# A change to a kernel

A Trainium2 kernel in raw Bass. Each change is traced through the code before it is run; then its result is given, and at the end why.

## The inputs

From the reference program:

~~~python
kernel_name = 'mk_seq_preln_d2_jaxref_r4_c357a1'
~~~

The reference program's inputs, by name, type and shape:

~~~text
L0_attn_x: float32 [4, 1024, 256]
L0_attn_Wp: float32 [256, 256]
L0_attn_bp: float32 [256]
L0_attn_Wq: float32 [256, 256]
L0_attn_bq: float32 [256]
L0_attn_Wk: float32 [256, 256]
L0_attn_bk: float32 [256]
L0_attn_Wv: float32 [256, 256]
L0_attn_bv: float32 [256]
L0_attn_Wo: float32 [256, 256]
L0_attn_bo: float32 [256]
L0_ffn_router_w: float32 [256, 8]
L0_ffn_router_b: float32 [8]
L0_ffn_expert_up: float32 [8, 1024, 256]
L0_ffn_expert_down: float32 [8, 256, 1024]
L1_attn_Wq: float32 [1024, 256]
L1_attn_Wk: float32 [1024, 256]
L1_attn_Wv: float32 [1024, 256]
L1_attn_Wa: float32 [1024, 256]
L1_attn_ba: float32 [1024]
L1_attn_Wb: float32 [16, 256]
L1_attn_bb: float32 [16]
L1_attn_Wg: float32 [16, 256]
L1_attn_bg: float32 [16]
L1_attn_WaR: float32 [1024, 256]
L1_attn_baR: float32 [1024]
L1_attn_Wo: float32 [256, 1024]
L1_attn_ln_w: float32 [256]
L1_attn_ln_b: float32 [256]
L1_ffn_w_gate: float32 [704, 256]
L1_ffn_w_up: float32 [704, 256]
L1_ffn_w_down: float32 [256, 704]
~~~

## The kernel

This version passes the check below. Parts that the changes do not touch are left out, as marked.

~~~python
from contextlib import ExitStack
import numpy as np
import concourse.bass as bass
from concourse import mybir
ALU = mybir.AluOpType
ACT = mybir.ActivationFunctionType
F32 = mybir.dt.float32
BF16 = mybir.dt.bfloat16
U32 = mybir.dt.uint32
AX = mybir.AxisListType.X
P = 128
D = 256
KD = D // P
LN_EPS = 1e-5
class Chain:
    def __init__(self, eng, sem, per_trip=0):
        self.eng, self.sem, self.base, self.per_trip, self.n, self.trip = eng, sem, 0, per_trip, 0, None
    def enter(self, trip, per_trip):
        self.base += self.n
        self.n, self.trip, self.per_trip = 0, trip, per_trip
    def leave(self, trips):
        assert self.n == self.per_trip, (self.n, self.per_trip)
        self.base += trips * self.per_trip
        self.n, self.trip = 0, None
    def link(self, ins, apart=False):
        self.n += 1
        ins.then_inc(self.sem, 1)
        at = self.base + self.n
        at = at if self.trip is None else self.trip * self.per_trip + at
        if apart and self.trip is not None:
            wait_apart(self.eng, self.sem, at)
        else:
            self.eng.wait_ge(self.sem, at)
def wait_apart(eng, sem, at):
    eng.wait_ge(sem, at)
    eng.nop(nofuse=True)
class Scope:
    def __init__(self, nc, stack, tag):
        self.nc, self.stack, self.tag = nc, stack, tag
    def sb(self, name, shape, dt=F32):
        return self.stack.enter_context(self.nc.sbuf_tensor(f"{self.tag}_{name}", shape, dt))
    def psum(self, name, cols=512):
        return self.stack.enter_context(self.nc.psum_tensor(f"{self.tag}_{name}", [P, cols], F32))
    def sem(self, name):
        return self.stack.enter_context(self.nc.semaphore(f"{self.tag}_{name}"))
def rows(ap2, n):
    return ap2.partition_broadcast(P)
def local_attention(nc, x_in, consts, w, x_out, B, S, H):
    DH = D // H
    NT = S // P
    SW = S + 2
    TRIPS = NT * B // 2
    UN = 4
    TRIPS2 = NT * B // UN
    scale = DH ** -0.5
    with ExitStack() as stack:
        m = Scope(nc, stack, "la")
        ident = m.sb("ident", [P, P])
        mhalf = m.sb("mhalf", [P, 1])
        wp = m.sb("wp", [P, KD, D]); wq = m.sb("wq", [P, KD, D]); wkv = m.sb("wkv", [P, KD, 2 * D]); wo = m.sb("wo", [P, KD, D])
# ... lines 61 to 64 left out
        st = m.sb("st", [P, 2, 6]); mv = m.sb("mv", [P, 2, 2]); ve = m.sb("ve", [P, 2, 1]); rstd = m.sb("rstd", [P, 2, 1])
# ... lines 66 to 68 left out
        av = m.sb("av", [P, 3, D]); osum = m.sb("osum", [P, UN, D]); xb = m.sb("xb", [P, UN, D]); o = m.sb("o", [P, UN, D]); oT = m.sb("oT", [P, UN, KD, P]); y = m.sb("y", [P, UN, D])
        ps_t = [m.psum(f"ps_t{i}") for i in range(2)]
        ps_q = m.psum("ps_q")
        ps_kv = [m.psum(f"ps_kv{i}") for i in range(3)]
        ps_o = [m.psum(f"ps_o{i}") for i in range(2)]
        loaded = m.sem("loaded"); x_loaded = [m.sem(f"x_loaded{i}") for i in range(2)]
        var_ready = m.sem("var_ready"); rstd_ready = m.sem("rstd_ready"); z_ready = m.sem("z_ready")
        zT_psum = m.sem("zT_psum"); zT_ready = m.sem("zT_ready"); xp_psum = m.sem("xp_psum"); xp_ready = m.sem("xp_ready")
        halo_ready = m.sem("halo_ready"); win_ready = m.sem("win_ready"); qkv_psum = m.sem("qkv_psum"); kv_used = m.sem("kv_used")
        kv_copied = m.sem("kv_copied"); dve_chain = m.sem("dve_chain"); xb_ready = m.sem("xb_ready")
        scored = m.sem("scored"); exp_ready = m.sem("exp_ready"); o_ready = m.sem("o_ready"); oT_psum = m.sem("oT_psum")
        oT_ready = m.sem("oT_ready"); proj_psum = m.sem("proj_psum"); y_ready = m.sem("y_ready"); stored = [m.sem(f"stored{i}") for i in range(UN)]
        x2_loaded = [m.sem(f"x2_loaded{i}") for i in range(UN)]
        LOADS = 11
        xr = x_in.rearrange("b s d -> (b s) d")
        block = stack.enter_context(nc.Block())
        @block.sync
        def _(sp):
            for dst, src in ((ident[:], consts["ident"]), (mhalf[:], consts["mhalf"]),
                             (wp[:], w["WpT"].rearrange("(k p) n -> p k n", p=P)),
                             (wq[:], w["WqT"].rearrange("(k p) n -> p k n", p=P)),
                             (wkv[:], w["WkvT"].rearrange("(k p) n -> p k n", p=P)),
                             (wo[:], w["WoT"].rearrange("(k p) n -> p k n", p=P)),
                             (bp[:], w["bp"]), (bq[:], w["bq"].partition_broadcast(P)), (bk[:], w["bk"].partition_broadcast(P)),
                             (bv[:], w["bv"].partition_broadcast(P)), (bo[:], w["bo"].partition_broadcast(P))):
                sp.dma_start(dst, src).then_inc(loaded, 16)
            with sp.Fori(0, TRIPS) as i:
                for u in range(2):
                    sp.wait_ge(z_ready, i * 2)
                    sp.dma_start(x[:, u, :], xr[bass.ds(i * (2 * P) + u * P, P), :]).then_inc(x_loaded[u], 16)
            sp.wait_ge(xp_ready, KD * NT * B)
            with sp.Fori(0, TRIPS2) as i:
                for u in range(UN):
                    sp.wait_ge(xb_ready, i * UN)
                    sp.dma_start(x[:, u, :], xr[bass.ds(i * (UN * P) + u * P, P), :]).then_inc(x2_loaded[u], 16)
                for u in range(UN):
                    sp.wait_ge(y_ready, i * UN + u + 1)
                    sp.dma_start(x_out[bass.ds(i * (UN * P) + u * P, P), :], y[:, u, :]).then_inc(stored[u], 16)
            for u in range(UN):
                sp.wait_ge(stored[u], 16 * TRIPS2)
        @block.gpsimd
        def _(pool):
            pool.wait_ge(loaded, 16 * LOADS)
            with pool.Fori(0, TRIPS) as i:
                for u in range(2):
                    pool.wait_ge(var_ready, i * 2 + u + 1)
                    nc.gpsimd.tensor_tensor(rstd[:, u, :], ve[:, u, :], mhalf[:], ALU.pow).then_inc(rstd_ready, 1)
        @block.vector
        def _(dve):
            c = Chain(dve, dve_chain)
            dve.wait_ge(loaded, 16 * LOADS)
            with dve.Fori(0, TRIPS) as i:
                c.enter(i, 4)
                for u in range(2):
                    dve.wait_ge(x_loaded[u], i * 16 + 16)
# ... lines 124 to 165 left out
        def _(act):
# ... lines 167 to 188 left out
            def exps(t, u):
                act.wait_ge(scored, t * UN + (u + 1))
                nc.scalar.activation(ex[:], sc[:], ACT.Exp, scale=scale).then_inc(exp_ready, 1)
# ... lines 192 to 204 left out
        def _(pe):
            pe.wait_ge(loaded, 16 * LOADS)
            with pe.Fori(0, TRIPS) as t:
                for u in range(2):
                    n = t * 2 + u
                    pe.wait_ge(z_ready, n + 1)
                    for k in range(KD):
                        ins = nc.tensor.transpose(ps_t[u][:, k * P:(k + 1) * P], z[:, u, k * P:(k + 1) * P], ident[:])
                    ins.then_inc(zT_psum, 1)
                    pe.wait_ge(zT_ready, n + 1)
# ... lines 215 to 220 left out
            pe.wait_ge(xp_ready, KD * NT * B)
# ... lines 222 to 229 left out
            def output(t, u):
                pe.wait_ge(o_ready, t * UN + (u + 1))
                for k in range(KD):
                    ins = nc.tensor.transpose(ps_t[u % 2][:, k * P:(k + 1) * P], o[:, u, k * P:(k + 1) * P], ident[:])
                ins.then_inc(oT_psum, 1)
                pe.wait_ge(oT_ready, t * UN + (u + 1))
                pe.wait_ge(y_ready, t * UN + max(u - 1, 0))
                for k in range(KD):
                    ins = nc.tensor.matmul(ps_o[u % 2][:, 0:D], oT[:, u, k, :], wo[:, k, :], start=(k == 0), stop=(k == KD - 1))
                ins.then_inc(proj_psum, 1)
            with pe.Fori(0, TRIPS2) as t:
# ... lines 241 to 438 stand in the diff
    row = np.arange(P)
    b, s = row // C, row % C
    t = np.arange(C)
    same = b[:, None] == b[None, :]
    upto = same & (s[:, None] <= s[None, :])
    first_half = same & (s[:, None] < C // 2)
    cum = -(upto.astype(np.float32) - first_half.astype(np.float32))
# ... lines 446 to 453 left out
    mask = np.stack([strict_T, strict_T, upto_T, strict], axis=1)
    eye = (s[:, None] == t[None, :]).astype(np.float32)
    return {"cum": cum.astype(np.float32), "ends": ends.reshape(P, 2 * nb), "mask": mask.reshape(P, 4 * C), "eye": eye}
def delta_attention(nc, x_in, consts, w, x_out, B, S, H, DH):
    DI = H * DH
    NHP = H // 2
    NCH = S // C
# ... lines 461 to 466 stand in the diff
        wx = m.sb("wx", [P, KD, 5, DI]); wbg = m.sb("wbg", [P, KD, 2 * H]); wo = m.sb("wo", [P, NHP, D])
        ba = m.sb("ba", [P, 2, DI]); bbg = m.sb("bbg", [P, 2 * H]); lnw = m.sb("lnw", [P, D]); lnb = m.sb("lnb", [P, D])
        x = m.sb("x", [P, D]); z = m.sb("z", [P, D]); xz = m.sb("xz", [P, D]); xn = m.sb("xn", [P, D]); xnT = m.sb("xnT", [P, KD, P])
        st = m.sb("st", [P, 2, 6]); mv = m.sb("mv", [P, 2, 2]); ve = m.sb("ve", [P, 2]); rstd = m.sb("rstd", [P, 2])
        e = m.sb("e", [P, 2, DI])
        sp = m.sb("sp", [P, 2, DI])
        eG = m.sb("eG", [P, 2, DI]); eGn = m.sb("eGn", [P, 2, DI])
# ... lines 474 to 477 left out
        Kprev, Qp, bv, o, oT = e[:, 0], (Qp0, q), sp[:, 1], eG[:, 0], eG[:, 1].rearrange("p (h t) -> p h t", t=P)
        FS = m.sb("FS", [P, NHP, 3, P]); FR = m.sb("FR", [P, NHP, 2, P]); FK = m.sb("FK", [P, 2, NHP, P])
# ... lines 480 to 482 left out
        W = m.sb("W", [P, 2, 2, HG // 2, DH]); U = m.sb("U", [P, 2, 2, HG // 2, B, DH]); r = m.sb("r", [P, 2, HG // 2, DH]); y = m.sb("y", [P, D])
# ... lines 484 to 489 left out
        (loaded, x_loaded, var_ready, rstd_ready, z_ready, xn_ready, xT_psum, xT_ready, proj_psum, a_ready, k_ready, sq_ready, ss_ready, kinv_ready,
# ... lines 491 to 493 left out
         out_psum, out_ready, stored, xz_ready) = [m.sem(n) for n in names]
        per_head = lambda a: a.rearrange("p (h d) -> p h d", d=DH)
        over_head = lambda a, n=H: a.unsqueeze(2).to_broadcast([P, n, DH])
        LEVELS = 5
        HJ = HG // 2
# ... lines 499 to 519 left out
        def _(sp_):
# ... lines 521 to 529 left out
            def load_x(i):
                for b in range(B):
                    sp_.dma_start(x[b * C:(b + 1) * C, :], chunk_rows(x_in, i, b)).then_inc(x_loaded, 16)
# ... lines 533 to 543 left out
        def _(pool):
# ... lines 545 to 578 left out
        def _(dve):
# ... lines 580 to 595 left out
            def powers(i, g, lvl, rec):
                dve.wait_ge(dbl_psum, dbl_at(i, g, lvl, rec))
                out = power_ps[rec]
                if lvl > 0:
                    last = lvl == LEVELS - 1
# ... lines 601 to 703 left out
        def _(act):
# ... lines 705 to 747 left out
        def _(pe):
            mm = nc.tensor.matmul
            apart = lambda sem, at: wait_apart(pe, sem, at)
# ... lines 751 to 753 left out
            def gram(i, g, rec):
                F = (FS, FR)[rec]
                lo = 0 if rec == 0 else 1
                for b, q_, j in heads:
                    f, hp, rw = feat(q_), g * HJ + j, rows_of(b)
                    ins = mm(gram_ps[rw, q_, j, lo * C:3 * C], FK[f, rec, hp, rw], F[f, hp, lo - rec:3 - rec, rw], start=True, stop=True)
                ins.then_inc(gram_psum, 1)
            def double(i, g, lvl, rec):
# ... lines 762 to 766 left out
                for b, q_, j in heads:
                    rw = rows_of(b)
# ... lines 769 to 775 left out
            def state_w(i, g, rec):
# ... lines 777 to 780 left out
                F = (FS, FR)[rec]
                for b, q_, j in heads:
                    f, hp, rw = feat(q_), g * HJ + j, rows_of(b)
# ... lines 784 to 786 left out
            def state_parts(i, g, rec):
                apart(o_ready, i * NG + g)
                for b, q_, j in heads:
                    f, hp, rw = feat(q_), g * HJ + j, rows_of(b)
                    mm(po_ps[rw, q_, 0, j], FS[f, hp, 0, rw], M[f, 0, hp, b, :], start=(j == 0), stop=False, skip_group_check=True)
                for b, q_, j in heads:
                    f, hp, rw = feat(q_), g * HJ + j, rows_of(b)
                    mm(po_ps[rw, q_, 1, j], FS[f, hp, 2, rw], M[f, 0, hp, b, :], start=False, stop=False, skip_group_check=True)
                    mm(po_ps[rw, q_, 1, j], FR[f, hp, 1, rw], M[f, 1, hp, b, :], start=False, stop=False, skip_group_check=True)
            def solve(i, g, rec):
                apart((w_ready, wr_ready)[rec], once(i, g))
                apart(y_ready, y_at(i, g, LEVELS - 1, rec))
                for b, q_, j in heads:
                    rw = rows_of(b)
                    ins = mm(wu_ps[rw, q_, 2 + rec, j], TT[rw, rec, g % 2, q_, j], W[rw, rec, q_, j], start=True, stop=True)
                ins.then_inc((u_psum, ur_psum)[rec], 1)
            def inner_parts(i, g, rec):
                apart((u_ready, ur_ready)[rec], once(i, g))
                for b, q_, j in heads:
                    rw = rows_of(b)
# ... lines 807 to 811 left out
            def state_update(i, g, rec):
                for q_ in range(2):
                    for j in range(HJ):
                        col = (g * HG + 2 * j + q_) * DH
# ... lines 816 to 901 left out
def fp4_feed_forward(nc, x_in, consts, w, x_out, T, I):
    IC = -(-I // P)
    HI = I // 2
    NT = T // P
    UN = 4
    TRIPS = NT // UN
    WIDE = UN * D
    XB = 3
    with ExitStack() as stack:
        m = Scope(nc, stack, "ff")
        ident = m.sb("ident", [P, P]); mhalf = m.sb("mhalf", [P, 1])
        guT = [m.sb(f"guT{j}", [P, KD, I]) for j in range(2)]
        downT = m.sb("downT", [P, IC, D])
        x = m.sb("x", [P, XB, UN, D]); y = m.sb("y", [P, UN, D]); z = m.sb("z", [P, UN, D]); qz = m.sb("qz", [P, UN, D])
        zqT = m.sb("zqT", [P, 2, UN, KD, P])
        st = m.sb("st", [P, UN, 6]); mv = m.sb("mv", [P, UN, 2]); ve = m.sb("ve", [P, UN]); rstd = m.sb("rstd", [P, UN])
# ... lines 918 to 923 left out
        loaded = m.sem("loaded"); w_loaded = [m.sem(f"w_loaded{i}") for i in range(2)]; w_read = m.sem("w_read"); w_quantised = m.sem("w_quantised")
        wT_psum = m.sem("wT_psum"); wT_ready = m.sem("wT_ready"); chain = m.sem("chain")
        x_loaded = [m.sem(f"x_loaded{i}") for i in range(XB)]; var_ready = m.sem("var_ready"); rstd_ready = m.sem("rstd_ready")
        qz_ready = m.sem("qz_ready"); zT_psum = m.sem("zT_psum"); zT_ready = m.sem("zT_ready")
        gu_psum = m.sem("gu_psum"); silu_ready = m.sem("silu_ready"); h_ready = m.sem("h_ready"); qh_ready = m.sem("qh_ready")
        hT_psum = m.sem("hT_psum"); hT_ready = m.sem("hT_ready"); y_psum = m.sem("y_psum"); y_ready = m.sem("y_ready"); stored = [m.sem(f"stored{i}") for i in range(UN)]
# ... lines 930 to 984 left out
            def norm(t):
                b = t % XB
                dve.wait_ge(x_loaded[b], 16 * (t // XB + 1))
                for u in range(UN):
                    ins = nc.vector.bn_stats(st[:, u, :], x[:, b, u, :])
                c.link(ins)
                for u in range(UN):
                    ins = nc.vector.bn_aggr(mv[:, u, :], st[:, u, :])
                c.link(ins)
                nc.vector.tensor_scalar(ve[:], mv[:, :, 1], LN_EPS, None, ALU.add).then_inc(var_ready, 1)
# ... lines 995 to 1048 left out
            def copy_zT(t, p):
                act.wait_ge(zT_psum, t * 2 + p + 1)
                if t >= 2:
                    act.wait_ge(gu_psum, 2 * (t - 1) * UN)
                nc.scalar.copy(zqT[:, t % 2, 2 * p:2 * p + 2].rearrange("p u k t -> p (u k t)"), ps_z[:]).then_inc(zT_ready, 1)
# ... lines 1054 to 1059 left out
            def copy_hT(n):
                act.wait_ge(hT_psum, n + 1)
                if n >= 2:
                    act.wait_ge(y_psum, n - 1)
                nc.scalar.copy(hqT[:, n % 2, 0:4, :], ps_h[0][:].rearrange("p (k t) -> p k t", k=4))
                nc.scalar.copy(hqT[:, n % 2, 4, :], ps_h[1][:, 0:P])
                nc.scalar.copy(hqT[0:I - 5 * P, n % 2, 5, :], ps_h[1][0:I - 5 * P, P:2 * P]).then_inc(hT_ready, 1)
# ... lines 1067 to 1109 left out
            def transpose_h(n):
                pe.wait_ge(qh_ready, n + 1)
                if n >= 1:
                    pe.wait_ge(hT_ready, n)
                for k in range(IC):
                    width = min(P, I - k * P)
                    ins = nc.tensor.transpose(ps_h[k // 4][0:width, (k % 4) * P:(k % 4 + 1) * P], qh[:, n % 2, k * P:k * P + width], ident[:])
                ins.then_inc(hT_psum, 1)
# ... lines 1118 to 1137 left out
_OUT = (4, 1024, 256)
def build(nc, a, out):
    B, S, _ = _OUT
    T = B * S
    streams = [nc.dram_tensor(f"stream{i}", (T, D), F32).ap() for i in range(3)]
    consts = {n: a[n] for n in ("ident", "mhalf", "iota8", "cum", "ends", "mask", "eye")}
# ... lines 1144 to 1176 left out
~~~

## The check

Each version is built for the chip and then run in the instruction-level simulator with its race detector on. The run must end, and the outputs must be finite and agree with the reference within bounds. A version can fail by a data race, a semaphore race, a deadlock, NaN or inf, wrong values, a read of memory that it has not written, or a refusal by the build. The simulator fills memory that was never written with NaN and refuses most reads of bytes that still belong to an earlier tile. The race detector takes semaphore waits and drains, with what follows from them, as order. Queue order serves between TensorE's matmuls and transposes, except in the row-tile case below; on another engine it does not order a compute instruction's write after an earlier compute instruction's read, whatever the distance. It also counts as data races, when nothing orders them, two engines on one PSUM bank and 32-partition quadrant, reads included; two matmuls from different row tiles of one tiling mode into one bank and quadrant; and two Pool instructions in which different Q7 cores both read or both write the same 16 partitions, the cores being counted from each operand's start partition. A wait on an engine's compute instruction covers its earlier compute instructions. Most reads of SBUF or PSUM bytes last written under another tensor's name are refused, padding included.

## Change 1, to the kernel above

~~~diff
--- before.py
+++ after.py
@@ -241,198 +241,360 @@
                 for step, u in ((products, 0), (products, 1), (output, 0), (products, 2), (output, 1), (products, 3), (output, 2), (output, 3)):
                     step(t, u)
 def mixture_of_experts(nc, x_in, consts, w, x_out, T, E, F):
-    TT = 512
-    ST = TT // P
-    TRIPS = T // TT
+    ST = 4
+    TT = ST * P
+    GROUPS = T // TT
+    NT = T // P
     FB = F // P
-    UPS = 3
+    HF = F // 2
+    W = D + 2
+    REGION = T + P
+    DUMP = E * REGION
+    SLOT_TILES = (2 * T - E) // P + E
+    EW = KD * F
+    ZB = 3
     with ExitStack() as stack:
         m = Scope(nc, stack, "moe")
+        slots = nc.dram_tensor("moe_slots", (DUMP + P, W), F32).ap()
+        acc = nc.dram_tensor("moe_acc", (T + P, D), F32).ap()
+        consts["moe_out"] = acc
         ident = m.sb("ident", [P, P]); mhalf = m.sb("mhalf", [P, 1]); iota = m.sb("iota", [P, E])
-        up = m.sb("up", [P, E, KD, F]); down = m.sb("down", [P, E, FB, D])
         rw = m.sb("rw", [P, KD, E]); rb = m.sb("rb", [P, E])
-        acc = m.sb("acc", [P, 2, ST, D]); z = m.sb("z", [P, ST, D]); zT = m.sb("zT", [P, 2, KD, TT])
+        up = m.sb("up", [P, E * EW]); down = m.sb("down", [P, E * FB * D])
+        x = m.sb("x", [P, 2, ST, D]); zx = m.sb("zx", [P, 2, ST, 2, W]); zT = m.sb("zT", [P, KD, TT])
+        tri = m.sb("tri", [P, P]); ones = m.sb("ones", [P, P]); token = m.sb("token", [P, NT], U32); lane = m.sb("lane", [P, 1]); col = m.sb("col", [P, P])
+        base = m.sb("base", [P, E]); step = m.sb("step", [P, T // P]); pad = m.sb("pad", [P, W]); zero = m.sb("zero", [P, D])
         st = m.sb("st", [P, ST, 6]); mv = m.sb("mv", [P, ST, 2]); ve = m.sb("ve", [P, ST]); rstd = m.sb("rstd", [P, ST])
         lg = m.sb("lg", [P, ST, E]); top = m.sb("top", [P, ST, E]); ti = m.sb("ti", [P, ST, E], U32); tf = m.sb("tf", [P, ST, 2])
         lm = m.sb("lm", [P, ST, E]); pe_ = m.sb("pexp", [P, ST, E]); sm = m.sb("sm", [P, ST]); hot = m.sb("hot", [P, 2, ST, E])
-        comb = m.sb("comb", [P, 2, ST, E])
-        hT = [m.sb(f"hT{i}", [P, FB, TT]) for i in range(2)]
-        ps_t = m.psum("ps_t")
-        ps_up = [m.psum(f"ps_up{i}") for i in range(UPS)]
-        ps_dn = [m.psum(f"ps_dn{i}") for i in range(4)]
-        loaded = m.sem("loaded"); w_loaded = [m.sem(f"w_loaded{e}") for e in range(E)]
-        x_loaded = [m.sem(f"x_loaded{b}") for b in range(2)]; var_ready = m.sem("var_ready"); rstd_ready = m.sem("rstd_ready"); z_ready = m.sem("z_ready")
-        zT_psum = m.sem("zT_psum"); zT_ready = m.sem("zT_ready"); logit_psum = m.sem("logit_psum"); shifted = m.sem("shifted")
-        exp_ready = m.sem("exp_ready"); chain = m.sem("chain"); up_psum = m.sem("up_psum"); h_ready = m.sem("h_ready")
-        down_psum = m.sem("down_psum"); added = m.sem("added"); stored = [m.sem(f"stored{b}") for b in range(2)]
+        hsum = m.sb("hsum", [P, 2, ST, E]); before = m.sb("before", [P, 2, ST + 1, E])
+        rank = m.sb("rank", [P, ST, E]); prod = m.sb("prod", [P, 2, ST, E]); pos = m.sb("pos", [P, 2, ST]); idx = m.sb("idx", [P, 2, 2, ST], U32)
+        cnt = m.sb("cnt", [P, E]); more = m.sb("more", [P, E, T // P]); tiles = m.sb("tiles", [P, E]); upto = m.sb("upto", [P, 4, E])
+        past = m.sb("past", [P, E]); eidx = m.sb("eidx", [P, 2]); gone = m.sb("gone", [P, E]); first = m.sb("first", [P, 2]); table = m.sb("table", [P, 2])
+        padpos = m.sb("padpos", [P, E]); padidx = m.sb("padidx", [P, E], U32); where = m.sb("where", [1, 2, P], U32)
+        zs = m.sb("zs", [P, ZB, W]); zsT = m.sb("zsT", [P, 2, KD, P]); h = m.sb("h", [P, 2, F]); hT = m.sb("hT", [P, 2, FB, P]); y = m.sb("y", [P, 2, D])
+        ps_t = m.psum("ps_t"); ps_l = m.psum("ps_l")
+        ps_up = [m.psum(f"ps_up{i}") for i in range(2)]
+        ps_h = [m.psum(f"ps_h{i}") for i in range(2)]
+        ps_dn = [m.psum(f"ps_dn{i}") for i in range(2)]
+        loaded = m.sem("loaded"); w_loaded = m.sem("w_loaded"); x_loaded = [m.sem(f"x_loaded{b}") for b in range(2)]; made = m.sem("made"); made_dve = m.sem("made_dve")
+        copied_in = m.sem("copied_in"); cleared = m.sem("cleared")
+        var_ready = m.sem("var_ready"); rstd_ready = m.sem("rstd_ready"); z_ready = m.sem("z_ready"); z2_ready = m.sem("z2_ready")
+        zT_psum = m.sem("zT_psum"); zT_ready = m.sem("zT_ready"); logit_psum = m.sem("logit_psum"); shifted = m.sem("shifted"); exp_ready = m.sem("exp_ready")
+        hot_ready = m.sem("hot_ready"); rank_psum = m.sem("rank_psum"); idx_ready = m.sem("idx_ready"); chain = m.sem("chain"); mem_chain = m.sem("mem_chain")
+        scattered = [m.sem(f"scattered{b}") for b in range(2)]; padded = m.sem("padded")
+        count_psum = m.sem("count_psum"); pad_ready = m.sem("pad_ready"); table_ready = m.sem("table_ready"); table_psum = m.sem("table_psum"); where_ready = m.sem("where_ready")
+        zs_loaded = [m.sem(f"zs_loaded{b}") for b in range(ZB)]; sT_psum = m.sem("sT_psum"); sT_ready = m.sem("sT_ready"); up_psum = m.sem("up_psum"); h_ready = m.sem("h_ready")
+        hT_psum = m.sem("hT_psum"); hT_ready = m.sem("hT_ready"); down_psum = m.sem("down_psum"); y_ready = m.sem("y_ready"); added = [m.sem(f"added{b}") for b in range(2)]
         LOADS = 5
-        NORM_AT, TRANSPOSE_AT, LOGITS_AT, WEIGHTS_AT = 1, 2, 4, 5
-        def every_tile(eng, tile):
-            with eng.Fori(0, TRIPS // 2 - 1) as i:
-                tile(i * 2, 0, i, False)
-                tile(i * 2 + 1, 1, i, False)
-            tile(TRIPS - 2, 0, TRIPS // 2 - 1, False)
-            tile(TRIPS - 1, 1, TRIPS // 2 - 1, True)
         block = stack.enter_context(nc.Block())
         @block.sync
         def _(sp):
             for dst, src in ((ident[:], consts["ident"]), (mhalf[:], consts["mhalf"]), (iota[:], consts["iota8"].partition_broadcast(P)),
                              (rw[:], w["router_w"].rearrange("(k p) n -> p k n", p=P)), (rb[:], w["router_b"].partition_broadcast(P))):
                 sp.dma_start(dst, src).then_inc(loaded, 16)
-            def load_x(i, b):
-                sp.dma_start(acc[:, b], x_in[bass.ds(i * TT, TT), :].rearrange("(s p) d -> p s d", p=P)).then_inc(x_loaded[b], 16)
-            load_x(0, 0)
-            for e in range(E):
-                sp.dma_start(up[:, e], w["upT"][e].rearrange("(k p) f -> p k f", p=P)).then_inc(w_loaded[e], 16)
-                sp.dma_start(down[:, e], w["downT"][e].rearrange("(k p) f -> p k f", p=P)).then_inc(w_loaded[e], 16)
-            def tile(i, b, trip, last):
-                if not last:
-                    sp.wait_ge(stored[1 - b], (trip + b) * 16)
-                    load_x(i + 1, 1 - b)
-                sp.wait_ge(added, (i + 1) * (E * ST))
-                sp.dma_start(x_out[bass.ds(i * TT, TT), :].rearrange("(s p) d -> p s d", p=P), acc[:, b]).then_inc(stored[b], 16)
-            every_tile(sp, tile)
+            for g in range(GROUPS):
+                if g >= 2:
+                    sp.wait_ge(z_ready, (g - 1) * ST)
+                sp.dma_start(x[:, g % 2], x_in[g * TT:(g + 1) * TT, :].rearrange("(s p) d -> p s d", p=P)).then_inc(x_loaded[g % 2], 16)
+            sp.wait_ge(made, 6)
+            sp.wait_ge(made_dve, 2)
+            sp.dma_start(slots[DUMP:DUMP + P, :], pad[:]).then_inc(cleared, 16)
+            sp.dma_start(acc[T:T + P, :], zero[:]).then_inc(cleared, 16)
+            sp.wait_ge(where_ready, 1)
+            sp.wait_ge(cleared, 32)
+            sp.wait_ge(padded, 16 * E)
             for b in range(2):
-                sp.wait_ge(stored[b], 16 * (TRIPS // 2))
+                sp.wait_ge(scattered[b], 16 * 2 * ST * (GROUPS // 2))
+            for n in range(SLOT_TILES):
+                if n >= ZB:
+                    sp.wait_ge(added[(n - ZB) % 2], 16 * ((n - ZB) // 2 + 1))
+                row = sp.value_load(where[0:1, 1, n:n + 1], min_val=0, max_val=DUMP)
+                sp.dma_start(zs[:, n % ZB, :], slots[bass.ds(row, P), :]).then_inc(zs_loaded[n % ZB], 16)
         @block.gpsimd
         def _(pool):
+            nc.gpsimd.iota(token[:], [[P, NT]], base=0, channel_multiplier=1).then_inc(made, 1)
+            nc.gpsimd.iota(lane[:], [[0, 1]], base=0, channel_multiplier=1, allow_small_or_imprecise_dtypes=True).then_inc(made, 1)
+            nc.gpsimd.iota(col[:], [[1, P]], base=0, channel_multiplier=0, allow_small_or_imprecise_dtypes=True).then_inc(made, 1)
+            nc.gpsimd.iota(base[:], [[REGION, E]] if REGION < 32768 else None, base=0, channel_multiplier=0, allow_small_or_imprecise_dtypes=True).then_inc(made, 1)
+            nc.gpsimd.iota(step[:], [[P, T // P]], base=0, channel_multiplier=0, allow_small_or_imprecise_dtypes=True).then_inc(made, 1)
+            nc.gpsimd.iota(pad[:, D:D + 1].bitcast(U32), [[0, 1]], base=T, channel_multiplier=1).then_inc(made, 1)
             pool.wait_ge(loaded, 16 * LOADS)
-            with pool.Fori(0, TRIPS) as i:
-                pool.wait_ge(var_ready, i + 1)
+            def scatter(g):
+                b = g % 2
+                pool.wait_ge(idx_ready, g + 1)
+                pool.wait_ge(z2_ready, (g + 1) * ST)
+                for s in range(ST):
+                    for r in range(2):
+                        nc.gpsimd.indirect_dma_start(slots[:], bass.IndirectOffsetOnAxis(ap=idx[:, b, r, s:s + 1], axis=0),
+                                                     zx[:, b, s, r, :], None).then_inc(scattered[b], 16)
+            for g in range(GROUPS):
+                pool.wait_ge(var_ready, g + 1)
                 nc.gpsimd.tensor_tensor(rstd[:], ve[:], mhalf[:].to_broadcast([P, ST]), ALU.pow).then_inc(rstd_ready, 1)
+                if g > 0:
+                    scatter(g - 1)
+            scatter(GROUPS - 1)
+            pool.wait_ge(pad_ready, 1)
+            pool.wait_ge(made_dve, 1)
+            for e in range(E):
+                nc.gpsimd.indirect_dma_start(slots[:], bass.IndirectOffsetOnAxis(ap=padidx[:, e:e + 1], axis=0), pad[:], None).then_inc(padded, 16)
+            pool.wait_ge(copied_in, 16)
+            pool.wait_ge(cleared, 32)
+            for n in range(SLOT_TILES):
+                b = n % 2
+                pool.wait_ge(y_ready, n + 1)
+                if n > 0:
+                    pool.wait_ge(added[1 - b], 16 * ((n - 1) // 2 + 1))
+                nc.gpsimd.indirect_dma_start(acc[:], bass.IndirectOffsetOnAxis(ap=zs[:, n % ZB, D:D + 1].bitcast(U32), axis=0),
+                                             y[:, b, :], None, compute_op=ALU.add).then_inc(added[b], 16)
+            for b in range(2):
+                pool.wait_ge(added[b], 16 * ((SLOT_TILES - b + 1) // 2))
         @block.vector
         def _(dve):
             c = Chain(dve, chain)
+            nc.vector.memset(zero[:], 0.0)
+            nc.vector.memset(ones[:], 1.0)
+            nc.vector.memset(before[:, 1, ST, :], 0.0)
+            dve.wait_ge(made, 6)
+            nc.vector.memset(pad[:, 0:D], 0.0)
+            nc.vector.memset(pad[:, D + 1:W], 0.0).then_inc(made_dve, 1)
+            nc.vector.tensor_tensor(tri[:], col[:], lane[:].to_broadcast([P, P]), ALU.is_gt).then_inc(made_dve, 1)
+            dve.wait_ge(made_dve, 2)
             dve.wait_ge(loaded, 16 * LOADS)
-            def norm(i, b, trip):
-                dve.wait_ge(x_loaded[b], trip * 16 + 16)
+            def norm(g):
+                b = g % 2
+                dve.wait_ge(x_loaded[b], (g // 2 + 1) * 16)
                 for s in range(ST):
-                    ins = nc.vector.bn_stats(st[:, s, :], acc[:, b, s, :])
-                c.link(ins, apart=True)
+                    ins = nc.vector.bn_stats(st[:, s, :], x[:, b, s, :])
+                c.link(ins)
                 for s in range(ST):
                     ins = nc.vector.bn_aggr(mv[:, s, :], st[:, s, :])
                 c.link(ins)
                 nc.vector.tensor_scalar(ve[:], mv[:, :, 1], LN_EPS, None, ALU.add).then_inc(var_ready, 1)
-                dve.wait_ge(rstd_ready, i + 1)
+                if g >= 2:
+                    dve.wait_ge(scattered[b], (g // 2) * 16 * 2 * ST)
+                nc.vector.tensor_copy(zx[:, b, :, :, D].bitcast(U32), token[:, g * ST:(g + 1) * ST].unsqueeze(2).to_broadcast([P, ST, 2]))
+                dve.wait_ge(rstd_ready, g + 1)
                 for s in range(ST):
-                    nc.vector.tensor_scalar(z[:, s, :], acc[:, b, s, :], mv[:, s, 0:1], rstd[:, s:s + 1], ALU.subtract, ALU.mult).then_inc(z_ready, 1)
-            def shift(i):
-                dve.wait_ge(logit_psum, i + 1)
-                c.link(nc.vector.tensor_tensor(lg[:], ps_t[:, 0:ST * E].rearrange("p (s e) -> p s e", e=E),
+                    nc.vector.tensor_scalar(zx[:, b, s, 0, 0:D], x[:, b, s, :], mv[:, s, 0:1], rstd[:, s:s + 1], ALU.subtract, ALU.mult).then_inc(z_ready, 1)
+            def shift(g):
+                dve.wait_ge(logit_psum, g + 1)
+                c.link(nc.vector.tensor_tensor(lg[:], ps_l[:, 0:ST * E].rearrange("p (s e) -> p s e", e=E),
                                                rb[:].unsqueeze(1).to_broadcast([P, ST, E]), ALU.add))
                 c.link(nc.vector.tensor_reduce(sm[:], lg[:], AX, ALU.max))
                 nc.vector.tensor_tensor(lm[:], lg[:], sm[:].unsqueeze(2).to_broadcast([P, ST, E]), ALU.subtract).then_inc(shifted, 1)
-            def weights(i, b):
-                dve.wait_ge(exp_ready, i + 1)
+            def choose(g):
+                b = g % 2
+                dve.wait_ge(exp_ready, g + 1)
                 c.link(nc.vector.tensor_reduce(sm[:], pe_[:], AX, ALU.add))
                 c.link(nc.vector.reciprocal(sm[:], sm[:]))
-                c.link(nc.vector.tensor_tensor(pe_[:], pe_[:], sm[:].unsqueeze(2).to_broadcast([P, ST, E]), ALU.mult), apart=True)
+                c.link(nc.vector.tensor_tensor(pe_[:], pe_[:], sm[:].unsqueeze(2).to_broadcast([P, ST, E]), ALU.mult))
                 for s in range(ST):
-                    c.link(nc.vector.max(top[:, s, :], pe_[:, s, :]), apart=True)
-                    c.link(nc.vector.max_index(ti[:, s, :], top[:, s, :], pe_[:, s, :]), apart=True)
+                    ins = nc.vector.max(top[:, s, :], pe_[:, s, :])
+                c.link(ins)
+                nc.vector.tensor_copy(zx[:, b, :, :, D + 1], top[:, :, 0:2])
+                for s in range(ST):
+                    ins = nc.vector.max_index(ti[:, s, :], top[:, s, :], pe_[:, s, :])
+                c.link(ins)
                 c.link(nc.vector.tensor_copy(tf[:], ti[:, :, 0:2]))
                 for r in range(2):
-                    c.link(nc.vector.tensor_tensor(hot[:, r], iota[:].unsqueeze(1).to_broadcast([P, ST, E]),
-                                                   tf[:, :, r:r + 1].to_broadcast([P, ST, E]), ALU.is_equal))
-                    c.link(nc.vector.tensor_tensor(hot[:, r], hot[:, r], top[:, :, r:r + 1].to_broadcast([P, ST, E]), ALU.mult))
-                c.link(nc.vector.tensor_tensor(comb[:, b], hot[:, 0], hot[:, 1], ALU.add))
-            def tile(i, b, trip, last):
-                for e in range(E):
-                    if not last:
-                        if e == NORM_AT:
-                            norm(i + 1, 1 - b, trip + b)
-                        elif e == LOGITS_AT:
-                            shift(i + 1)
-                        elif e == WEIGHTS_AT:
-                            weights(i + 1, 1 - b)
-                    for s in range(ST):
-                        dve.wait_ge(down_psum, i * (E * ST) + (e * ST + s + 1))
-                        if e > 0:
-                            dve.wait_ge(added, i * (E * ST) + ((e - 1) * ST + s + 1))
-                        nc.vector.scalar_tensor_tensor(acc[:, b, s, :], ps_dn[s][:, 0:D], comb[:, b, s, e:e + 1], acc[:, b, s, :],
-                                                       ALU.mult, ALU.add).then_inc(added, 1)
-            norm(0, 0, 0)
-            shift(0)
-            weights(0, 0)
-            with dve.Fori(0, TRIPS // 2 - 1) as i:
-                c.enter(i, 2 * (13 + 2 * ST))
-                tile(i * 2, 0, i, False)
-                tile(i * 2 + 1, 1, i, False)
-                c.leave(TRIPS // 2 - 1)
-            tile(TRIPS - 2, 0, TRIPS // 2 - 1, False)
-            tile(TRIPS - 1, 1, TRIPS // 2 - 1, True)
+                    ins = nc.vector.tensor_tensor(hot[:, r], iota[:].unsqueeze(1).to_broadcast([P, ST, E]),
+                                                  tf[:, :, r:r + 1].to_broadcast([P, ST, E]), ALU.is_equal)
+                c.link(ins)
+                c.link(nc.vector.tensor_tensor(hsum[:, b], hot[:, 0], hot[:, 1], ALU.add))
+                c.link(nc.vector.tensor_copy(before[:, b, 0, :], before[:, 1 - b, ST, :]))
+                for s in range(ST):
+                    ins = nc.vector.tensor_tensor(before[:, b, s + 1, :], before[:, b, s, :], hsum[:, b, s, :], ALU.add)
+                    if s < ST - 1:
+                        c.link(ins)
+                ins.then_inc(hot_ready, 1)
+                dve.wait_ge(hot_ready, g + 1)
+            def place(g):
+                b = g % 2
+                dve.wait_ge(rank_psum, g + 1)
+                c.link(nc.vector.tensor_tensor(rank[:], ps_l[:, P:P + ST * E].rearrange("p (s e) -> p s e", e=E),
+                                               base[:].unsqueeze(1).to_broadcast([P, ST, E]), ALU.add))
+                for r in range(2):
+                    ins = nc.vector.tensor_tensor(prod[:, r], hot[:, r], rank[:], ALU.mult)
+                c.link(ins)
+                c.link(nc.vector.tensor_reduce(pos[:], prod[:], AX, ALU.add))
+                if g >= 2:
+                    dve.wait_ge(scattered[b], (g // 2) * 16 * 2 * ST)
+                nc.vector.tensor_copy(idx[:, b], pos[:]).then_inc(idx_ready, 1)
+            norm(0)
+            for g in range(GROUPS):
+                shift(g)
+                if g + 1 < GROUPS:
+                    norm(g + 1)
+                choose(g)
+                place(g)
+            dve.wait_ge(count_psum, 1)
+            c.link(nc.vector.tensor_copy(cnt[:], ps_l[:, 2 * P:2 * P + E]))
+            c.link(nc.vector.tensor_tensor(padpos[:], cnt[:], base[:], ALU.add))
+            c.link(nc.vector.tensor_tensor(padpos[:], padpos[:], lane[:].to_broadcast([P, E]), ALU.add))
+            nc.vector.tensor_copy(padidx[:], padpos[:]).then_inc(pad_ready, 1)
+            c.link(nc.vector.tensor_tensor(more[:], cnt[:].unsqueeze(2).to_broadcast([P, E, T // P]), step[:].unsqueeze(1).to_broadcast([P, E, T // P]), ALU.is_gt))
+            c.link(nc.vector.tensor_reduce(tiles[:], more[:], AX, ALU.add))
+            nc.vector.tensor_copy(upto[:, 0, 0:1], tiles[:, 0:1])
+            c.link(nc.vector.tensor_tensor(upto[:, 0, 1:E], tiles[:, 1:E], tiles[:, 0:E - 1], ALU.add))
+            nc.vector.tensor_copy(upto[:, 1, 0:2], upto[:, 0, 0:2])
+            c.link(nc.vector.tensor_tensor(upto[:, 1, 2:E], upto[:, 0, 2:E], upto[:, 0, 0:E - 2], ALU.add))
+            nc.vector.tensor_copy(upto[:, 2, 0:4], upto[:, 1, 0:4])
+            c.link(nc.vector.tensor_tensor(upto[:, 2, 4:E], upto[:, 1, 4:E], upto[:, 1, 0:E - 4], ALU.add))
+            c.link(nc.vector.tensor_tensor(past[:], upto[:, 2, :], lane[:].to_broadcast([P, E]), ALU.is_le))
+            c.link(nc.vector.tensor_tensor(gone[:], past[:], tiles[:], ALU.mult))
+            nc.vector.tensor_reduce(eidx[:, 0:1], past[:], AX, ALU.add)
+            c.link(nc.vector.tensor_reduce(first[:, 0:1], gone[:], AX, ALU.add))
+            nc.vector.tensor_scalar(table[:, 0:1], eidx[:, 0:1], float(E - 1), float(EW), ALU.min, ALU.mult)
+            nc.vector.tensor_scalar(eidx[:, 1:2], eidx[:, 0:1], float(REGION), None, ALU.mult)
+            c.link(nc.vector.tensor_tensor(first[:, 1:2], lane[:], first[:, 0:1], ALU.subtract))
+            c.link(nc.vector.tensor_scalar(first[:, 1:2], first[:, 1:2], float(P), None, ALU.mult))
+            c.link(nc.vector.tensor_tensor(eidx[:, 1:2], eidx[:, 1:2], first[:, 1:2], ALU.add))
+            nc.vector.tensor_scalar(table[:, 1:2], eidx[:, 1:2], float(DUMP), None, ALU.min).then_inc(table_ready, 1)
+            dve.wait_ge(table_psum, 1)
+            nc.vector.tensor_copy(where[0:1, :, :], ps_l[0:1, 0:2 * P].rearrange("p (c t) -> p c t", c=2)).then_inc(where_ready, 1)
+            def copy_hT(n):
+                for j in range(2):
+                    dve.wait_ge(hT_psum, 2 * n + j + 1)
+                    if n >= 2:
+                        dve.wait_ge(down_psum, n - 1)
+                    nc.vector.tensor_copy(hT[:, n % 2, j * (FB // 2):(j + 1) * (FB // 2), :], ps_h[j][:].rearrange("p (f t) -> p f t", t=P)).then_inc(hT_ready, 1)
+            def weigh(n):
+                dve.wait_ge(down_psum, n + 1)
+                if n >= 2:
+                    dve.wait_ge(added[n % 2], 16 * (n // 2))
+                nc.vector.tensor_scalar(y[:, n % 2, :], ps_dn[n % 2][:, 0:D], zs[:, n % ZB, D + 1:W], None, ALU.mult).then_inc(y_ready, 1)
+            for n in range(SLOT_TILES):
+                dve.wait_ge(zs_loaded[n % ZB], 16 * (n // ZB + 1))
+                copy_hT(n)
+                weigh(n)
         @block.scalar
         def _(act):
-            def copy_zT(i, b):
-                for k in range(KD):
-                    act.wait_ge(zT_psum, i * KD + (k + 1))
-                    nc.scalar.copy(zT[:, b, k, :], ps_t[:]).then_inc(zT_ready, 1)
-            def exps(i):
-                act.wait_ge(shifted, i + 1)
+            act.dma_start(acc[0:T, :], x_in[:, :]).then_inc(copied_in, 16)
+            for e in range(E):
+                act.dma_start(up[:, e * EW:(e + 1) * EW].rearrange("p (k f) -> p k f", k=KD), w["upT"][e].rearrange("(k p) f -> p k f", p=P)).then_inc(w_loaded, 16)
+                act.dma_start(down[:, e * EW:(e + 1) * EW].rearrange("p (k f) -> p k f", k=FB), w["downT"][e].rearrange("(k p) f -> p k f", p=P)).then_inc(w_loaded, 16)
+            def copies(g):
+                b = g % 2
+                act.wait_ge(zT_psum, 2 * g + 1)
+                nc.scalar.copy(zT[:, 0, :], ps_t[:]).then_inc(zT_ready, 1)
+                for s in range(ST):
+                    act.wait_ge(z_ready, g * ST + s + 1)
+                    nc.scalar.copy(zx[:, b, s, 1, 0:D], zx[:, b, s, 0, 0:D]).then_inc(z2_ready, 1)
+                act.wait_ge(zT_psum, 2 * g + 2)
+                nc.scalar.copy(zT[:, 1, :], ps_up[0][:]).then_inc(zT_ready, 1)
+            for g in range(GROUPS):
+                copies(g)
+                act.wait_ge(shifted, g + 1)
+                if g > 0:
+                    act.wait_ge(idx_ready, g)
                 nc.scalar.activation(pe_[:], lm[:], ACT.Exp).then_inc(exp_ready, 1)
-            def tile(i, b, trip, last):
-                for e in range(E):
-                    if e >= 2:
-                        act.wait_ge(down_psum, i * (E * ST) + (e - 1) * ST)
-                    if not last and e == TRANSPOSE_AT:
-                        copy_zT(i + 1, 1 - b)
-                    elif not last and e == WEIGHTS_AT:
-                        exps(i + 1)
-                    for f in range(FB):
-                        act.wait_ge(up_psum, i * (E * FB) + (e * FB + f + 1))
-                        nc.scalar.activation(hT[e % 2][:, f, :], ps_up[(e * FB + f) % UPS][:], ACT.Gelu).then_inc(h_ready, 1)
-            copy_zT(0, 0)
-            exps(0)
-            every_tile(act, tile)
+            def copy_sT(n):
+                act.wait_ge(sT_psum, n + 1)
+                nc.scalar.copy(zsT[:, n % 2], ps_t[:, 0:D].rearrange("p (k t) -> p k t", k=KD)).then_inc(sT_ready, 1)
+            def gelu(n, j):
+                act.wait_ge(up_psum, 2 * n + j + 1)
+                if n >= 2:
+                    act.wait_ge(hT_psum, 2 * (n - 2) + j + 1)
+                nc.scalar.activation(h[:, n % 2, j * HF:(j + 1) * HF], ps_up[j][:], ACT.Gelu).then_inc(h_ready, 1)
+            copy_sT(0)
+            for n in range(SLOT_TILES):
+                gelu(n, 0)
+                gelu(n, 1)
+                if n + 1 < SLOT_TILES:
+                    copy_sT(n + 1)
         @block.tensor
         def _(pe):
             pe.wait_ge(loaded, 16 * LOADS)
-            def up_products(i, b, e):
-                pe.wait_ge(w_loaded[e], 32)
-                for f in range(FB):
-                    n = e * FB + f
-                    pe.wait_ge(h_ready, i * (E * FB) + max(n - UPS + 1, 0))
-                    for k in range(KD):
-                        ins = nc.tensor.matmul(ps_up[n % UPS][:], up[:, e, k, f * P:(f + 1) * P], zT[:, b, k, :],
-                                               start=(k == 0), stop=(k == KD - 1))
-                    ins.then_inc(up_psum, 1)
-            def down_products(i, e):
-                pe.wait_ge(h_ready, i * (E * FB) + (e + 1) * FB)
-                for s in range(ST):
-                    pe.wait_ge(added, i * (E * ST) + max((e - 1) * ST + s + 1, 0))
-                    for f in range(FB):
-                        ins = nc.tensor.matmul(ps_dn[s][:, 0:D], hT[e % 2][:, f, s * P:(s + 1) * P], down[:, e, f, :],
-                                               start=(f == 0), stop=(f == FB - 1))
-                    ins.then_inc(down_psum, 1)
-            def transposes(i):
-                pe.wait_ge(shifted, i)
+            pe.wait_ge(made_dve, 2)
+            def transposes(g):
+                b = g % 2
                 for k in range(KD):
-                    if k > 0:
-                        pe.wait_ge(zT_ready, i * KD + k)
+                    bank = (ps_t, ps_up[0])[k]
+                    if g > 0:
+                        pe.wait_ge(zT_ready, 2 * (g - 1) + k + 1)
                     for s in range(ST):
-                        pe.wait_ge(z_ready, i * ST + (s + 1))
-                        ins = nc.tensor.transpose(ps_t[:, s * P:(s + 1) * P], z[:, s, k * P:(k + 1) * P], ident[:])
+                        pe.wait_ge(z_ready, g * ST + s + 1)
+                        ins = nc.tensor.transpose(bank[:, s * P:(s + 1) * P], zx[:, b, s, 0, k * P:(k + 1) * P], ident[:])
                     ins.then_inc(zT_psum, 1)
-            def logits(i, b):
-                pe.wait_ge(zT_ready, (i + 1) * KD)
+            def logits(g):
+                pe.wait_ge(zT_ready, 2 * (g + 1))
+                if g > 0:
+                    pe.wait_ge(shifted, g)
                 for s in range(ST):
                     for k in range(KD):
-                        ins = nc.tensor.matmul(ps_t[:, s * E:(s + 1) * E], zT[:, b, k, s * P:(s + 1) * P], rw[:, k, :],
-                                               start=(k == 0), stop=(k == KD - 1))
+                        ins = nc.tensor.matmul(ps_l[:, s * E:(s + 1) * E], zT[:, k, s * P:(s + 1) * P], rw[:, k, :], start=(k == 0), stop=(k == KD - 1))
                 ins.then_inc(logit_psum, 1)
-            def tile(i, b, trip, last):
-                for e in range(E):
-                    if not last and e == TRANSPOSE_AT:
-                        transposes(i + 1)
-                    elif not last and e == LOGITS_AT:
-                        logits(i + 1, 1 - b)
-                    up_products(i, b, e)
-                    if e > 0:
-                        down_products(i, e - 1)
-                down_products(i, E - 1)
+            def ranks(g):
+                b = g % 2
+                pe.wait_ge(hot_ready, g + 1)
+                if g > 0:
+                    pe.wait_ge(idx_ready, g)
+                nc.tensor.matmul(ps_l[:, P:P + ST * E], tri[:], hsum[:, b].rearrange("p s e -> p (s e)"), start=True, stop=False)
+                nc.tensor.matmul(ps_l[:, P:P + ST * E], ones[:], before[:, b, 0:ST, :].rearrange("p s e -> p (s e)"), start=False, stop=True).then_inc(rank_psum, 1)
             transposes(0)
-            logits(0, 0)
-            every_tile(pe, tile)
+            for g in range(GROUPS):
+                logits(g)
+                if g + 1 < GROUPS:
+                    transposes(g + 1)
+                ranks(g)
+            nc.tensor.matmul(ps_l[:, 2 * P:2 * P + E], ones[:], before[:, (GROUPS - 1) % 2, ST, :], start=True, stop=True).then_inc(count_psum, 1)
+            pe.wait_ge(table_ready, 1)
+            for i in range(2):
+                ins = nc.tensor.matmul(ps_l[0:1, i * P:(i + 1) * P], table[:, i:i + 1], ident[:], start=True, stop=True)
+            ins.then_inc(table_psum, 1)
+            pe.wait_ge(where_ready, 1)
+            pe.wait_ge(w_loaded, 2 * E * 16)
+            expert = {}
+            def load_experts(n0):
+                for n in range(n0, min(n0 + 2, SLOT_TILES)):
+                    expert[n] = pe.value_load(where[0:1, 0, n:n + 1], min_val=0, max_val=(E - 1) * EW)
+            def transpose_rows(n):
+                pe.wait_ge(zs_loaded[n % ZB], 16 * (n // ZB + 1))
+                if n >= 1:
+                    pe.wait_ge(sT_ready, n)
+                for k in range(KD):
+                    ins = nc.tensor.transpose(ps_t[:, k * P:(k + 1) * P], zs[:, n % ZB, k * P:(k + 1) * P], ident[:])
+                ins.then_inc(sT_psum, 1)
+            def up_half(n, j):
+                pe.wait_ge(sT_ready, n + 1)
+                if n >= 1:
+                    pe.wait_ge(h_ready, 2 * (n - 1) + j + 1)
+                for k in range(KD):
+                    ins = nc.tensor.matmul(ps_up[j][:], zsT[:, n % 2, k, :], up[:, bass.ds(expert[n] + (k * F + j * HF), HF)], start=(k == 0), stop=(k == KD - 1))
+                ins.then_inc(up_psum, 1)
+            def transpose_h(n):
+                for j in range(2):
+                    pe.wait_ge(h_ready, 2 * n + j + 1)
+                    if n >= 1:
+                        pe.wait_ge(hT_ready, 2 * (n - 1) + j + 1)
+                    for f in range(FB // 2):
+                        ins = nc.tensor.transpose(ps_h[j][:, f * P:(f + 1) * P], h[:, n % 2, (j * (FB // 2) + f) * P:(j * (FB // 2) + f + 1) * P], ident[:])
+                    ins.then_inc(hT_psum, 1)
+            def down_rows(n):
+                if n >= 2:
+                    pe.wait_ge(y_ready, n - 1)
+                for j in range(2):
+                    pe.wait_ge(hT_ready, 2 * n + j + 1)
+                    for f in range(j * (FB // 2), (j + 1) * (FB // 2)):
+                        ins = nc.tensor.matmul(ps_dn[n % 2][:, 0:D], hT[:, n % 2, f, :], down[:, bass.ds(expert[n] + f * D, D)], start=(f == 0), stop=(f == FB - 1))
+                ins.then_inc(down_psum, 1)
+            load_experts(0)
+            transpose_rows(0)
+            up_half(0, 0)
+            up_half(0, 1)
+            transpose_rows(1)
+            for n in range(SLOT_TILES):
+                if n % 2 == 0:
+                    load_experts(n + 2)
+                if n + 1 < SLOT_TILES:
+                    up_half(n + 1, 0)
+                transpose_h(n)
+                if n + 1 < SLOT_TILES:
+                    up_half(n + 1, 1)
+                if n + 2 < SLOT_TILES:
+                    transpose_rows(n + 2)
+                down_rows(n)
 C = 32
 HG = 4
 def delta_consts():
@@ -461,6 +623,7 @@
     NG = H // HG
     GW = HG * DH
     with ExitStack() as stack:
+        x_in = consts["moe_out"]
         m = Scope(nc, stack, "da")
         ident = m.sb("ident", [P, P]); mhalf = m.sb("mhalf", [P, 1])
         cum = m.sb("cum", [P, P]); ends = m.sb("ends", [P, 2 * B]); mask = m.sb("mask", [P, 4 * C]); eye = m.sb("eye", [P, C])
~~~

### Trace

1. The diff, in order.
 - Shapes: `ST=4`, `TT=512`, `GROUPS`, `NT`, `HF`, `W=D+2`, `REGION`, `DUMP`, `SLOT_TILES`, `EW`, `ZB=3`.
 - DRAM: `moe_slots` and `moe_acc`; the result is handed on as `consts["moe_out"]`.
 - SBUF: flat `up` and `down`, plus `zx`, `tri`, `ones`, `token`, `before`, `hsum`, `idx`, `table`, `where`, `zs`, `h`, `hT`, `y` and small ones.
 - PSUM: `ps_t`, `ps_l`, `ps_up` x2, `ps_h` x2, `ps_dn` x2. Many semaphores are new.
 - sync: x loads, clears of dump rows, then slot reads through `value_load(where)`.
 - gpsimd: iotas, `pow`, `scatter(g)`, pad scatters, accumulating scatters into `acc`.
 - vector: `norm`, `shift`, `choose`, `place`, the table, then `copy_hT` and `weigh`.
 - scalar: copy into `acc`, weight loads, `copies`, `exps`, `copy_sT`, `gelu`.
 - tensor: `transposes`, `logits`, `ranks`, count, table, then the slot pipeline.
 - `delta_attention` takes `x_in = consts["moe_out"]`.

2. Shapes and space. T = 4096 and E = 8. `ps_up[j][:]` has 512 columns, so HF = 512 and F = 1024 fit the code. FB = 8 and EW = 2048, which equals FB*D, so `expert[n]` indexes both `up` and `down`. SLOT_TILES = 8184//128 + 8 = 71. PSUM is exactly 8 banks. SBUF: `up` 64 KiB, `down` 64 KiB, `zx` 16.1 KiB, `x`, `h`, `hT` 8 KiB each, `zT` 4 KiB, and about 20 KiB of the rest; that is about 192 KiB, more than 5 KiB below 208 KiB.

3. Start. Six iotas reach `made` = 6. DVE waits for 6 before it writes `pad` and `tri`; PE and SP wait for `made_dve` 2, and the wait covers the earlier memsets of `zero`, `ones` and `before[:, 1, ST, :]`. Each has a writer before its first read.

4. Does `x` get overwritten early? The load of group 2 waits for `z_ready` >= 4, which is the end of `norm(0)`; group 7 waits for 24, the end of `norm(5)`. `x_loaded[b]` gets one DMA at a time, since the next is issued after values computed from the previous. Closed by `sp.wait_ge(z_ready, (g - 1) * ST)`.

5. Does `zx[b]` get overwritten under a scatter? One group has 8 DMAs, 128 increments. `norm(2)` waits for `scattered[0]` >= 128, and `norm(7)` for `scattered[1]` >= 384, three groups. The scatter itself waits for `z2_ready`, so the ACT copies are done too. The PE read of `zx[b]` in group g-2 is covered by `logit_psum`, for which `shift(g-1)` waited before `norm(g)`.

6. Can that wait deadlock? `norm(2)` runs inside DVE step g=1, before `choose(1)`. It needs `scatter(0)`, which Pool does at g=1 after `rstd_ready` 2, with `idx_ready` 1 from `place(0)`. That came earlier on DVE. Then Pool goes to `var_ready` 3, which `norm(2)` has incremented. No cycle.

7. `zT` has a single buffer. ACT writes `zT[:, 0]` for g+1 after `zT_psum` 2(g+1)+1, from `transposes(g+1)`, which PE issues after `logits(g)`. The wait covers the logits read. `pe_` is protected by `act.wait_ge(idx_ready, g)`.

8. Bank `ps_l` holds logits in columns 0:32, ranks in 128:160 and the count in 256:264, 1056 bytes at most: one 2 KiB bank, all four quadrants. So each PE write must be ordered against every DVE read, whichever columns are meant. The readers are `shift(g)` (`ps_l[:, 0:ST * E]`) and `place(g)` (`ps_l[:, P:P + ST * E]`).

9. `ranks(g)` against `shift(g)`: PE waits for `hot_ready` g+1, after shift on DVE. Ordered.

10. `logits(g+1)` against `place(g)`: PE order is transposes(0), logits(0), transposes(1), ranks(0), logits(1). `ranks(0)` raises `rank_psum` to 1. DVE then runs `tensor_tensor(rank[:], ps_l[:, P:P + ST * E]...)`. What holds PE at `logits(1)`? `pe.wait_ge(zT_ready, 4)` and `pe.wait_ge(shifted, 1)`.
 - `shifted` 1 comes from `shift(0)`, before `choose(0)`.
 - `zT_ready` 4 comes from ACT `copies(1)`, which needs `zT_psum` 4 and `z_ready` 8. Both follow `norm(1)`, which DVE ran before `choose(0)`. ACT before that did exp(0), which needs only `shifted` 1.
 - Neither reaches `place(0)`. The `idx_ready` wait stands only in `ranks`, as `if g > 0: pe.wait_ge(idx_ready, g)`, one instruction group too late.
 So the matmuls of `logits(1)` into `ps_l[:, 0:32]` and the DVE read of `ps_l[:, 128:160]` are unordered.

11. Could something transitive close it? The middle trip g=4: `logits(5)` waits for `zT_ready` 12 and `shifted` 5; ACT `copies(5)` comes after `act.wait_ge(idx_ready, 4)`, which is `place(3)`. `place(4)` is still uncovered. The last: the count matmul into `ps_l[:, 2 * P:2 * P + E]` follows `ranks(7)` with no wait, while `place(7)` reads the bank. The same fault, on every trip. The Trainium skill's page on PSUM says collisions are by bank and quadrant, disjoint columns included, so the column split does not help.

12. The rest, briefly. The table matmuls wait for `table_ready`, after the count read. `where` is waited for by SP and PE. In the slot pipeline, `zs` reload n waits for `added` of n-3, and `ps_dn[n % 2]` for `y_ready` n-1. `transpose_rows(n+2)` before `down_rows(n)` needs `added` of tile n-1, already past its down product: no cycle. Accumulating scatters are serialised by `added[1 - b]`. How the detector treats the data-dependent rows of the scatters into `slots` cannot be read from the printed lines; it would give the same class if anything.

13. Weighing. Space and rules show no refusal by the build, and no deadlock was found. The first fault met is in group 0: `place(0)` reads bank `ps_l` while PE has only stale waits before `logits(1)` writes it. No semaphore path orders them, so a race detector should report it. The forecast is a data race, a PSUM bank conflict between PE and DVE.

Verdict before the run: it fails with a data race (chance of passing: 5 in 100).

### Result

The version failed with a data race.

~~~text
PsumBankConflict: PSUM bank conflict (core 0): DVE READ(moe_ps_l) and the earlier PE WRITE(moe_ps_l) both use PSUM bank 1, partitions 0-31, and nothing orders them: the earlier instruction is PE instruction #610 and engine DVE is only synchronized with PE instructions through #602.
Prior Instruction I-4656 :  PE Matmult out=[dt.float32@moe_ps_l_set+24:[[512, 128], [1, 8]]] in=[dt.float32@moe_rw_set+8:[[16, 128], [1, 8]], dt.float32@moe_zT_set+896:[[1024, 128], [1, 128]]] start_tensor_calc=False stop_tensor_calc=True tile_size=(128, 128) tile_position=(0, 0)  update:S[moe_logit_psum]++1
Current Instruction I-2674 : DVE TensorTensor wait:S[moe_rank_psum]>=1 out=[dt.float32@moe_rank_set:[[32, 128], [1, 32]]] in=[dt.float32@moe_ps_l_set+128:[[512, 128], [1, 32]], dt.float32@moe_base_set:[[8, 128], [0, 4], [1, 8]]] op=AluOpType.add  update:S[moe_chain]++1
~~~

## Why change 1 failed

Another version passed the same check. Against the failing version (the hunks that bear on the fault; 6 others are left out):

~~~diff
--- before.py
+++ after.py
@@ -412,7 +416,7 @@
             def place(g):
                 b = g % 2
                 dve.wait_ge(rank_psum, g + 1)
-                c.link(nc.vector.tensor_tensor(rank[:], ps_l[:, P:P + ST * E].rearrange("p (s e) -> p s e", e=E),
+                c.link(nc.vector.tensor_tensor(rank[:], ps_dn[0][:, 0:ST * E].rearrange("p (s e) -> p s e", e=E),
                                                base[:].unsqueeze(1).to_broadcast([P, ST, E]), ALU.add))
                 for r in range(2):
                     ins = nc.vector.tensor_tensor(prod[:, r], hot[:, r], rank[:], ALU.mult)
@@ -429,7 +433,7 @@
                 choose(g)
                 place(g)
             dve.wait_ge(count_psum, 1)
-            c.link(nc.vector.tensor_copy(cnt[:], ps_l[:, 2 * P:2 * P + E]))
+            c.link(nc.vector.tensor_copy(cnt[:], ps_dn[1][:, 0:E]))
             c.link(nc.vector.tensor_tensor(padpos[:], cnt[:], base[:], ALU.add))
             c.link(nc.vector.tensor_tensor(padpos[:], padpos[:], lane[:].to_broadcast([P, E]), ALU.add))
             nc.vector.tensor_copy(padidx[:], padpos[:]).then_inc(pad_ready, 1)
@@ -530,18 +534,18 @@
                 pe.wait_ge(hot_ready, g + 1)
                 if g > 0:
                     pe.wait_ge(idx_ready, g)
-                nc.tensor.matmul(ps_l[:, P:P + ST * E], tri[:], hsum[:, b].rearrange("p s e -> p (s e)"), start=True, stop=False)
-                nc.tensor.matmul(ps_l[:, P:P + ST * E], ones[:], before[:, b, 0:ST, :].rearrange("p s e -> p (s e)"), start=False, stop=True).then_inc(rank_psum, 1)
+                nc.tensor.matmul(ps_dn[0][:, 0:ST * E], tri[:], hsum[:, b].rearrange("p s e -> p (s e)"), start=True, stop=False)
+                nc.tensor.matmul(ps_dn[0][:, 0:ST * E], ones[:], before[:, b, 0:ST, :].rearrange("p s e -> p (s e)"), start=False, stop=True).then_inc(rank_psum, 1)
             transposes(0)
             for g in range(GROUPS):
                 logits(g)
                 if g + 1 < GROUPS:
                     transposes(g + 1)
                 ranks(g)
-            nc.tensor.matmul(ps_l[:, 2 * P:2 * P + E], ones[:], before[:, (GROUPS - 1) % 2, ST, :], start=True, stop=True).then_inc(count_psum, 1)
+            nc.tensor.matmul(ps_dn[1][:, 0:E], ones[:], before[:, (GROUPS - 1) % 2, ST, :], start=True, stop=True).then_inc(count_psum, 1)
             pe.wait_ge(table_ready, 1)
             for i in range(2):
-                ins = nc.tensor.matmul(ps_l[0:1, i * P:(i + 1) * P], table[:, i:i + 1], ident[:], start=True, stop=True)
+                ins = nc.tensor.matmul(ps_h[0][0:1, i * P:(i + 1) * P], table[:, i:i + 1], ident[:], start=True, stop=True)
             ins.then_inc(table_psum, 1)
             pe.wait_ge(where_ready, 1)
             pe.wait_ge(w_loaded, 2 * E * 16)
~~~

The message names the last matmul of a logits group, which writes `ps_l` (`moe_ps_l_set+24`, the s = 3 columns 24:32), against the DVE add in `place(0)`, which waits only for `moe_rank_psum>=1` and reads columns 128:160 of the same tensor.

PE order is `ranks(0)`, then `logits(1)`. Before it writes, `logits(1)` waits for `zT_ready` 4 and `shifted` 1. The first follows from `norm(1)` and the ACT copies, the second from `shift(0)`. DVE runs `norm(1)` and `shift(0)` before `place(0)`, and the ACT copies do not wait for `place(0)`, so nothing holds PE back until the read is done. DVE is synchronised through #602, likely the second `ranks(0)` matmul. #610 is eight instructions later, which fits the 4 x 2 matmuls of `logits(1)`.

The deciding rule is from the message and the check: two engines on one bank and quadrant need an order, whatever the columns.

The repair cures it. Ranks move to `ps_dn[0]` and the count to `ps_dn[1]`. `ps_l` then holds only logits, guarded by `pe.wait_ge(shifted, g)`, while the rank bank is guarded by `pe.wait_ge(idx_ready, g)`.

The Trainium skill's page on PSUM reports the same for trn2: overlapping accesses, disjoint columns included, raise `PSUM_COLLISION` and can give the reader wrong data. A chip would be harmed when the two coincide (not run).

The trace in hindsight. The forecast was right, with the pair that the message names. Step 10 decided it, with step 8 supplying the bank layout.

Step 10 has one false phrase: "The `idx_ready` wait stands only in `ranks`". The code also has `act.wait_ge(idx_ready, g)` and Pool's `pool.wait_ge(idx_ready, g + 1)`; it is true of PE alone. Step 11 takes the ACT wait into account, so the finding stands. Step 8's list of readers is too short: DVE also reads `ps_l` in the copies into `cnt` and `where`, and the table matmuls also write the bank, in columns 0:256 of partition 0. Step 12 covers the table matmuls against the copy into `cnt` with `table_ready`; the copy into `where` waits for `table_psum`. Step 1 lists `exps` under scalar, but the change removes that function and puts the Exp activation directly in the loop.

Step 11's second instance, the count matmul against `place(7)`, is absent from the passing version: `ps_dn[1]` against `ps_dn[0]`. The doubt in step 12 about scatters into `slots` is not settled by what is printed: the message names only the `ps_l` pair, and six hunks of the passing version are left out. Step 2's "about 20 KiB of the rest" is an estimate.

To carry over. When several small matmul results share one PSUM bank at different columns, check each PE write against every other engine's read of that whole bank, including the next group's first write against the current group's last read.
